# Start-up convolution taps redistributed among TensorE, the ScalarE/GpSimd pair and VectorE, with the start-up schedules adjusted to match

A Trainium2 kernel in raw Bass, reviewed for correctness before it was run.

## The reference

~~~python
import numpy as np
import jax
import jax.numpy as jnp
def _softmax(x, axis=-1):
    return jax.nn.softmax(x, axis=axis)
def _gelu(x):
    return jax.nn.gelu(x, approximate=True)
def _silu(x):
    return jax.nn.silu(x)
def _sigmoid(x):
    return jax.nn.sigmoid(x)
def _layernorm(x, axis=-1, eps=1e-05):
    m = jnp.mean(x, axis=axis, keepdims=True)
    v = jnp.var(x, axis=axis, keepdims=True)
    return (x - m) / jnp.sqrt(v + eps)
def _scatter_add(tgt, idx, src, axis=0):
    return tgt.at[idx].add(src)
def _segment_sum(src, seg, n):
    return jax.ops.segment_sum(src, seg, n)
kernel_name = 'mk_cond_resid_d2_seqx_r4_eb8187'
def setup_inputs(seed: int=0):
    np.random.seed(seed)
    _w = jnp.asarray
    def _rec_inputs():
        import jax
        import jax.numpy as jnp
        _rk = jax.random.key(seed)
        x = -0.0003929 + 0.9999 * jax.random.normal(jax.random.fold_in(_rk, 1), (16, 256, 256), jnp.float32)
        _lenS = 256 - jax.random.randint(jax.random.fold_in(_rk, 7), (16,), 0, max(1, 256 // 4) + 1, jnp.int32)
        _lenS2 = 256 - jax.random.randint(jax.random.fold_in(_rk, 8), (16,), 0, max(1, 256 // 4) + 1, jnp.int32)
        cond_1024 = 0.00061147 + 0.102565 * jax.random.normal(jax.random.fold_in(_rk, 11), (16, 256), jnp.float32)
        return (x, cond_1024)
    x, cond_1024 = _rec_inputs()
    def _L0_cond_setup():
        import jax, jax.numpy as jnp
        import numpy as np
        key = jax.random.key(seed)
        ks = jax.random.split(key, 8)
        B, L, D, N, K = (4, 1024, 256, 64, 4)
        return {'x': jax.random.normal(ks[0], (B, L, D), dtype=jnp.float32), 'conv_w': jax.random.normal(ks[1], (K, 1, D), dtype=jnp.float32) * 0.1, 'conv_b': jnp.zeros((D,), dtype=jnp.float32), 'Wp': jax.random.normal(ks[2], (D, 2 * N), dtype=jnp.float32) * (1.0 / np.sqrt(D)), 'bp': jnp.zeros((2 * N,), dtype=jnp.float32), 'Ws': jax.random.normal(ks[3], (D, N), dtype=jnp.float32) * (1.0 / np.sqrt(D)), 'bs': jnp.zeros((N,), dtype=jnp.float32), 'A_log': jax.random.normal(ks[4], (N,), dtype=jnp.float32) * 0.02, 'dt_log': jax.random.normal(ks[5], (N,), dtype=jnp.float32) * 0.02, 'Wo': jax.random.normal(ks[6], (N, D), dtype=jnp.float32) * (1.0 / np.sqrt(N)), 'bo': jnp.zeros((D,), dtype=jnp.float32)}
    _L0_cond_all = _L0_cond_setup()
    _L0_cond_in = {k: v for k, v in _L0_cond_all.items() if k in ('conv_b', 'Wp', 'bp', 'Ws', 'bs', 'A_log', 'dt_log', 'Wo', 'bo')}
    del _L0_cond_all
    def _L1_cond_setup():
        import jax, jax.numpy as jnp
        import numpy as np
        import math
        N, T, D, H = (128, 128, 256, 256)
        key = jax.random.key(seed)
        k1, k2, k3, k4 = jax.random.split(key, 4)
        x = jax.random.normal(k1, (N, T, D), dtype=jnp.float32)
        h0 = jax.random.normal(k2, (N, H), dtype=jnp.float32)
        Wx = jax.random.normal(k3, (D, H), dtype=jnp.float32) / math.sqrt(D)
        Wh = jax.random.normal(k4, (H, H), dtype=jnp.float32) / math.sqrt(H)
        b = jnp.zeros((H,), dtype=jnp.float32)
        return {'x': x, 'h0': h0, 'Wx': Wx, 'Wh': Wh, 'b': b}
    _L1_cond_all = _L1_cond_setup()
    _L1_cond_in = {k: v for k, v in _L1_cond_all.items() if k in ('Wx', 'Wh', 'b')}
    del _L1_cond_all
    return {'x': x, 'cond_1024': cond_1024, 'L0_cond_conv_b': _L0_cond_in['conv_b'], 'L0_cond_Wp': _L0_cond_in['Wp'], 'L0_cond_bp': _L0_cond_in['bp'], 'L0_cond_Ws': _L0_cond_in['Ws'], 'L0_cond_bs': _L0_cond_in['bs'], 'L0_cond_A_log': _L0_cond_in['A_log'], 'L0_cond_dt_log': _L0_cond_in['dt_log'], 'L0_cond_Wo': _L0_cond_in['Wo'], 'L0_cond_bo': _L0_cond_in['bo'], 'L1_cond_Wx': _L1_cond_in['Wx'], 'L1_cond_Wh': _L1_cond_in['Wh'], 'L1_cond_b': _L1_cond_in['b']}
def reference(x, cond_1024, L0_cond_conv_b, L0_cond_Wp, L0_cond_bp, L0_cond_Ws, L0_cond_bs, L0_cond_A_log, L0_cond_dt_log, L0_cond_Wo, L0_cond_bo, L1_cond_Wx, L1_cond_Wh, L1_cond_b):
    import jax
    import jax.numpy as jnp
    def _L0_cond_ref(x, conv_w, conv_b, Wp, bp, Ws, bs, A_log, dt_log, Wo, bo):
        import jax, jax.numpy as jnp
        import numpy as np
        B, L, D = x.shape
        K = conv_w.shape[0]
        N = Ws.shape[1]
        x_pad = jnp.pad(x, ((0, 0), (K - 1, 0), (0, 0)))
        conv = conv_b + sum((x_pad[:, k:k + L, :] * conv_w[k, 0] for k in range(K)))
        proj = conv @ Wp + bp
        B_t = jax.nn.softplus(proj[..., :N])
        C_t = jnp.tanh(proj[..., N:])
        u = x @ Ws + bs
        A = -jax.nn.softplus(A_log)
        dt = jax.nn.softplus(dt_log)
        decay = 1.0 + dt * A
        def step(state, inputs):
            u_t, b_t, c_t = inputs
            state = decay * state + dt * b_t * u_t
            return (state, c_t * state)
        init = jnp.zeros((B, N), dtype=x.dtype)
        xs = tuple((jnp.swapaxes(a, 0, 1) for a in (u, B_t, C_t)))
        _, ys = jax.lax.scan(step, init, xs, unroll=4)
        y = jnp.swapaxes(ys, 0, 1)
        return y @ Wo + bo
    def _L1_cond_ref(x, h0, Wx, Wh, b):
        import jax, jax.numpy as jnp
        import numpy as np
        import math
        N, T, D, H = (128, 128, 256, 256)
        xW = jnp.einsum('ntd,dh->nth', x, Wx) + b
        def step(h_prev, xw_t):
            h_next = jnp.tanh(h_prev @ Wh + xw_t)
            return (h_next, h_next)
        _, hs = jax.lax.scan(step, h0, jnp.swapaxes(xW, 0, 1))
        return jnp.swapaxes(hs, 0, 1)
    x = x + _L0_cond_ref(x, cond_1024[:, None, :], L0_cond_conv_b, L0_cond_Wp, L0_cond_bp, L0_cond_Ws, L0_cond_bs, L0_cond_A_log, L0_cond_dt_log, L0_cond_Wo, L0_cond_bo)
    x = x + _L1_cond_ref(x, cond_1024, L1_cond_Wx, L1_cond_Wh, L1_cond_b)
    return x
_drawn_inputs = setup_inputs
def setup_inputs(seed=0):
    import zlib
    import numpy as np
    out = dict(_drawn_inputs(seed))
    spreads = {'L0_cond_conv_b': (0.0, 0.1),
     'L0_cond_bp': (0.0, 0.1),
     'L0_cond_bs': (0.0, 0.1),
     'L0_cond_bo': (0.0, 0.1),
     'L1_cond_b': (0.0, 0.1)}
    factors = {'L0_cond_A_log': 22.436, 'L0_cond_dt_log': 8.0}
    for name, (base, spread) in spreads.items():
        noise = np.random.default_rng([zlib.crc32(name.encode()), seed]).standard_normal(out[name].shape)
        drawn = base * np.exp(spread * noise) if base else spread * noise
        out[name] = jnp.asarray(drawn.astype(out[name].dtype))
    for name, factor in factors.items():
        out[name] = (out[name] * factor).astype(out[name].dtype)
    return out
~~~

## The kernel before

This version passed the check below.

Parts that the change does not touch are left out, as marked.

~~~python
import concourse.bass as bass
from concourse import mybir
from contextlib import ExitStack
FP32 = mybir.dt.float32
BF16 = mybir.dt.bfloat16
ACT = mybir.ActivationFunctionType
ALU = mybir.AluOpType
SQUARE_SCALE = 0.5188665390014648
LOG1P = [(-0.042396362870931625, 0.8761447668075562), (-0.7386612892150879, 0.7267640233039856),
         (-1.2038626670837402, 0.11630015820264816), (0.5237411260604858, 0.29748833179473877)]
class Chunk:
    def __init__(self, lap, at):
        self.lap, self.at = lap, at
    def __add__(self, d):
        return Chunk(self.lap, self.at + d)
    def count(self, per_chunk, plus):
        v = per_chunk * self.at + plus
        return v if isinstance(self.lap, int) else self.lap * (4 * per_chunk) + v
    def laps(self, per_lap, plus=0):
        v = per_lap * (self.at // 4 + 1 + plus)
        return v if isinstance(self.lap, int) else self.lap * per_lap + v
    @property
    def slot(self):
        return self.at % 4
    @property
    def pair(self):
        return self.at % 2
def build(nc, x, cond, conv_b, Wp, bp, Ws, bs, A_log, dt_log, Wo, bo, Wx, Wh, b, out):
    B, L, D = x.shape
    N = Ws.shape[1]
    TAPS = B
    P = 128
    HALVES = D // P
    STEPS = 16
    COLS = STEPS * B
    CHUNKS = L // STEPS
    RING = 4
    HALO = (TAPS - 1) * B
    TILE_T = P // B
    TILES = COLS // P
    BH = B // 2
    POOL_TAPS = 8
    PE_TAPS = {0: (4, 6), 1: (4, 6), 2: (3, 3)}
    FIRST_POOL_TAPS = {1: (4, 4), 2: (5, 5)}
    FIRST_LOOPED, LAPS = 1, 3
    assert CHUNKS == FIRST_LOOPED + RING * LAPS + 3 and 2 * N == P and TILES == 2 and HALVES == 2
    ctx = ExitStack()
    with ctx:
        def sb(name, shape, dt=FP32):
            return ctx.enter_context(nc.sbuf_tensor(name, shape, dt))
        def sem(name):
            return ctx.enter_context(nc.semaphore(name))
        MOST = max(max(taps) for taps in PE_TAPS.values())
        Wp_sb = sb("Wp_sb", [P, HALVES, 2 * N])
        Ws_sb = sb("Ws_sb", [P, HALVES, N])
        Wx_sb = sb("Wx_sb", [P, HALVES, D])
        Wh_sb = sb("Wh_sb", [P, HALVES, D])
        Wh_rest = sb("Wh_rest", [P, HALVES, D])
        Wh_parts = sb("Wh_parts", [P, 3, HALVES, D], BF16)
        diagonals = sb("diagonals", [P, HALVES, MOST, P])
        Wo_bo = sb("Wo_bo", [N + 1, D])
        Wo_boT = sb("Wo_boT", [P, HALVES, N + 1])
        Wox = sb("Wox", [N + 1, D])
        b_row = sb("b_row", [N + 1, D])
        cond_rows = sb("cond_rows", [B + 1, D])
        bp_row = sb("bp_row", [1, 2 * N])
        n_rows = sb("n_rows", [3, N])
        columns = sb("columns", [P, HALVES * (TAPS + 1) + 4])
        taps = columns[:, 0:HALVES * (TAPS + 1)].rearrange("p (h k) -> p h k", h=HALVES)
        conv_bT = taps[:, :, TAPS]
        after = HALVES * (TAPS + 1)
        bp_col = columns[:, after:after + 1]
        bs_col = columns[:, after + 1:after + 2]
        logs = columns[:, after + 2:after + 4]
        warm = sb("warm", [P, len(LOG1P)])
        logs_abs = sb("logs_abs", [P, 2])
        logs_exp = sb("logs_exp", [P, 2])
        logs_squares = sb("logs_squares", [P, len(LOG1P), 2])
        logs_sp = sb("logs_sp", [P, 2])
        dt_A = sb("dt_A", [P, 1])
        decay = sb("decay", [P, 1])
        decays = sb("decays", [P, BH, STEPS])
        ident = sb("ident", [P, P])
        x_rows = sb("x_rows", [P, RING, TILES, D])
        x_again = sb("x_again", [P, RING, TILES, D])
        xT = sb("xT", [P, HALVES, HALO + RING * COLS])
        products = sb("products", [P, 4, COLS])
        pool_conv = sb("pool_conv", [P, 2, HALVES, COLS])
        conv = sb("conv", [P, 2, HALVES, COLS])
        z_abs = sb("z_abs", [P, BH, STEPS])
        z_exp = sb("z_exp", [P, BH, STEPS])
        z_squares = sb("z_squares", [P, len(LOG1P), BH, STEPS])
        z_relu = sb("z_relu", [P, BH, STEPS])
        shifts = sb("shifts", [P, len(LOG1P)])
        u_sb = sb("u_sb", [P, BH, STEPS])
        c_tanh = sb("c_tanh", [P, BH, STEPS])
        drive = sb("drive", [P, BH, STEPS])
        state = sb("state", [P, 2, BH, STEPS])
        yT = sb("yT", [N + 1, RING, COLS])
        hT = sb("hT", [P, RING, HALVES, COLS])
        h_rest = sb("h_rest", [P, 2, HALVES, B])
        h_last = sb("h_last", [P, 2, HALVES, B], BF16)
        out_rows = sb("out_rows", [P, RING, D])
        BANK = 512
        psum = ctx.enter_context(nc.psum_tensor("psum", [P, 8 * BANK], FP32))
        rec_ps = [psum[:, 2 * q * BANK:2 * (q + 1) * BANK].rearrange("p (m n) -> p m n", m=HALVES)
                  for q in range(2)]
        xt_ps, proj_ps, *out_ps = [psum[:, q * BANK:(q + 1) * BANK] for q in range(4, 8)]
        w_in = {n: sem("in_" + n) for n in ("Wp", "Ws", "Wx", "Wh", "Wo", "bo", "b", "cond", "conv_b", "vectors")}
        rows_in = [sem(f"rows_in{r}") for r in range(RING)]
        again_in = [sem(f"again_in{r}") for r in range(RING)]
        cleared = sem("cleared")
        ident_ready = sem("ident_ready")
        taps_ps_ready = sem("taps_ps_ready")
        vectors_ps_ready = sem("vectors_ps_ready")
        vectors_ready = sem("vectors_ready")
        shifts_ready = sem("shifts_ready")
        diagonals_ready = sem("diagonals_ready")
        diagonal_sums = sem("diagonal_sums")
        act_warm = sem("act_warm")
        taps_ready = sem("taps_ready")
        h0_ready = sem("h0_ready")
        WoT_ps_ready = sem("WoT_ps_ready")
        WoT_ready = sem("WoT_ready")
        Wox_ps_ready = sem("Wox_ps_ready")
        Wox_copied = sem("Wox_copied")
        Wox_ready = sem("Wox_ready")
        split = sem("split")
        consts = sem("consts")
        logs_act = sem("logs_act")
        xt_ps_ready = sem("xt_ps_ready")
        xt_ready = sem("xt_ready")
        halo_ready = sem("halo_ready")
        pool_step = sem("pool_step")
        product_ready = sem("product_ready")
        pool_base = [sem(f"pool_base{h}") for h in range(HALVES)]
        conv_step = [sem(f"conv_step{h}") for h in range(HALVES)]
        conv_ready = [sem(f"conv_ready{h}") for h in range(HALVES)]
        proj_ready = sem("proj_ready")
# ... lines 140 to 156 left out
        SPLITS = 4
        CLEARED = 4
        FIRST_AT = dict(project=3, transposes=0, evacuate=2, absolutes=5, exponential=6, squares={7: (0, 1), 8: (2, 3)},
                        relus=9, inputs=10, tanhs=11,
                        tail={7: (0,), 8: (1,), 9: (2,), 10: (3, 4), 11: (5, 6), 12: (7, 8), 13: (9,)})
        USUAL_AT = dict(project=0, transposes=4, evacuate=6, absolutes=2, exponential=3,
                        squares={4: (0,), 5: (1,), 6: (2,), 7: (3,)}, relus=8, inputs=9, tanhs=10,
                        tail={5: (0,), 6: (1,), 7: (2,), 8: (3,), 9: (4,), 10: (5,), 11: (6, 7), 12: (8, 9)})
        CARRIED = 7
        CHAIN = len(LOG1P) + 4
# ... lines 167 to 174 left out
        PRODUCTS = HALVES * POOL_TAPS
        SUMS = HALVES * (POOL_TAPS - 1)
        FIRST_SUMS = sum(FIRST_POOL_TAPS[1]) + sum(FIRST_POOL_TAPS[2])
        def is_early(c):
            return isinstance(c.lap, int) and c.at in FIRST_POOL_TAPS
        def sums_before(c, h, k):
            if is_early(c):
                first = sum(FIRST_POOL_TAPS[1]) * (c.at - 1) + sum(FIRST_POOL_TAPS[c.at][:h]) + k - PE_TAPS[c.at][h]
                return lambda plus: first + plus
            return lambda plus: (c + -3).count(SUMS, FIRST_SUMS + h * (POOL_TAPS - 1) + k - 1 + plus)
        def product_slot(c, h, k):
            return sums_before(Chunk(0, c.at), h, k)(0) % 4
        def dve_first(c, h):
            return PE_TAPS[c.at][h] + FIRST_POOL_TAPS[c.at][h] if is_early(c) else POOL_TAPS
        def dve_taps_before(c, h, k):
            steps = [TAPS - PE_TAPS[0][h]] + [TAPS - dve_first(Chunk(0, n), h) - 1 for n in FIRST_POOL_TAPS]
            if is_early(c):
                return sum(steps[:c.at]) + k - dve_first(c, h)
# ... lines 193 to 230 left out
        def _(pool):
# ... lines 232 to 253 left out
            for h in range(HALVES):
                n = max(PE_TAPS[c][h] for c in PE_TAPS)
                pool.tensor_tensor(diagonals[:, h, 0:n, :], ident[:, :].unsqueeze(1).broadcast_to([P, n, P]),
                                   taps[:, h, 0:n].unsqueeze(2).broadcast_to([P, n, P]),
# ... lines 258 to 262 left out
            pool.tensor_tensor(Wh_parts[:, 2, :, :], Wh_rest[:, :, :], Wh_parts[:, 1, :, :], ALU.subtract).then_inc(split, 1)
            for n in FIRST_POOL_TAPS:
                for h in range(HALVES):
                    for k in range(FIRST_POOL_TAPS[n][h]):
                        add_taps(Chunk(0, n), h, PE_TAPS[n][h] + k, PE_TAPS[n][h])
            def window(c, w):
                if exists(w, 3):
# ... lines 270 to 277 left out
        def _(act):
# ... lines 279 to 294 left out
                act.wait_ge(xt_ready, c.count(HALVES, h + 1))
                end = HALO + COLS * RING
                nc.scalar.activation(xT[:, h, 0:HALO], xT[:, h, end - HALO:end], ACT.Copy).then_inc(halo_ready, 1)
            def from_diagonals(n, h):
                act.wait_ge(diagonal_sums, n * HALVES + h + 1)
                nc.scalar.activation(pool_conv[:, n % 2, h, :], rec_ps[1][:, h, (n - 1) * COLS:n * COLS], ACT.Identity,
                                     bias=conv_bT[:, h:h + 1]).then_inc(pool_base[h], 1)
            def multiply(c, h, k):
                at = HALO + COLS * c.slot + (k - TAPS + 1) * B
                src = xT[:, h, at:at + COLS]
                weight = taps[:, h, k:k + 1]
                if k == 0:
                    act.wait_ge(xt_ready, c.count(HALVES, h + 1))
                    if c.slot == 0 and c.at >= RING:
                        act.wait_ge(halo_ready, c.laps(HALVES, -1))
                    act.wait_ge(conv_ready[h], c.count(1, -1))
                    nc.scalar.activation(pool_conv[:, c.pair, h, :], src, ACT.Identity, scale=weight,
                                         bias=conv_bT[:, h:h + 1]).then_inc(pool_base[h], 1)
                    return
                if is_early(c) and k == PE_TAPS[c.at][h]:
                    act.wait_ge(xt_ready, c.count(HALVES, h + 1))
                if not (c.at == 1 and is_early(c) and sums_before(c, h, k)(0) < 4):
                    act.wait_ge(pool_step, sums_before(c, h, k)(-3))
                nc.scalar.activation(products[:, product_slot(c, h, k), :], src, ACT.Copy,
                                     scale=weight).then_inc(product_ready, 1)
            FIRST_PRODUCTS = [(n, h, PE_TAPS[n][h] + k) for n in FIRST_POOL_TAPS for h in range(HALVES)
                              for k in range(FIRST_POOL_TAPS[n][h])]
            FIRST_PRODUCTS += [(3, i // POOL_TAPS, i % POOL_TAPS) for i in range(PRODUCTS - CARRIED)]
            def multiply_first(first, end):
                for n, h, k in FIRST_PRODUCTS[first:end]:
                    multiply(Chunk(0, n), h, k)
            def absolutes(c):
                act.wait_ge(proj_ready, c.count(1, 1))
                if c.at >= 1:
                    act.wait_ge(y_ready, c.count(2, 0))
                for half, rows in packed:
                    nc.scalar.activation(z_abs[rows, :, :], unpacked(proj_ps[0:N, 0:COLS], half), ACT.Abs,
                                         bias=bp_col[0:N, :]).then_inc(abs_ready, 1)
            def exponential(c):
                act.wait_ge(abs_ready, c.count(2, 2))
                nc.scalar.activation(z_exp[:, :, :], z_abs[:, :, :], ACT.Exp, scale=-1.0).then_inc(exp_ready, 1)
            def squares(c, factors):
                if 0 in factors:
                    act.wait_ge(exp_ready, c.count(1, 1))
                for i in factors:
                    nc.scalar.activation(z_squares[:, i, :, :], z_exp[:, :, :], ACT.Square, scale=SQUARE_SCALE,
                                         bias=shifts[:, i:i + 1]).then_inc(squares_ready, 1)
            def relus(c):
                for half, rows in packed:
                    nc.scalar.activation(z_relu[rows, :, :], unpacked(proj_ps[0:N, 0:COLS], half), ACT.Relu,
                                         bias=bp_col[0:N, :]).then_inc(relu_ready, 1)
            def inputs(c):
                for half, rows in packed:
                    nc.scalar.activation(u_sb[rows, :, :], unpacked(proj_ps[0:N, COLS:2 * COLS], half),
                                         ACT.Identity, bias=bs_col[0:N, :]).then_inc(u_ready, 1)
            def tanhs(c):
                for half, rows in packed:
                    last = nc.scalar.activation(c_tanh[rows, :, :], unpacked(proj_ps[N:P, 0:COLS], half),
                                                ACT.Tanh, bias=bp_col[N:P, :])
                    last.then_inc(tanh_ready, 1)
            evacuate(Chunk(0, 0), 0)
            evacuate(Chunk(0, 0), 1)
            act.wait_ge(taps_ready, 1)
            nc.scalar.activation(hT[:, RING - 1, :, COLS - B:COLS], taps[:, :, 0:TAPS], ACT.Copy).then_inc(h_ready, 1)
            evacuate(Chunk(0, 1), 0)
            evacuate(Chunk(0, 1), 1)
            act.wait_ge(vectors_ps_ready, 1)
            nc.scalar.activation(columns[:, after:], out_ps[1][:, 0:4], ACT.Copy).then_inc(vectors_ready, 1)
            act.wait_ge(vectors_ready, 1)
            nc.scalar.activation(logs_abs[:, :], logs, ACT.Abs).then_inc(logs_act, 1)
            act.wait_ge(logs_act, 1)
            nc.scalar.activation(logs_exp[:, :], logs_abs[:, :], ACT.Exp, scale=-1.0).then_inc(logs_act, 1)
            act.wait_ge(logs_act, 2)
            for i in range(len(LOG1P)):
                nc.scalar.activation(logs_squares[:, i, :], logs_exp[:, :], ACT.Square, scale=SQUARE_SCALE,
                                     bias=shifts[:, i:i + 1]).then_inc(logs_act, 1)
            act.wait_ge(WoT_ps_ready, 1)
            nc.scalar.activation(Wo_boT[:, :, :], out_ps[1][:, 4:4 + HALVES * (N + 1)].rearrange("p (k n) -> p k n", k=HALVES),
                                 ACT.Copy).then_inc(WoT_ready, 1)
            inputs(Chunk(0, 0))
            act.wait_ge(w_in["Wh"], 16)
            nc.scalar.activation(Wh_parts[:, 0, :, :], Wh_sb[:, :, :], ACT.Copy).then_inc(split, 1)
            multiply_first(0, 4)
            act.wait_ge(split, 2)
            nc.scalar.activation(Wh_parts[:, 1, :, :], Wh_rest[:, :, :], ACT.Copy).then_inc(split, 1)
            from_diagonals(1, 0)
            absolutes(Chunk(0, 0))
            exponential(Chunk(0, 0))
            squares(Chunk(0, 0), (0, 1, 2, 3))
            relus(Chunk(0, 0))
            multiply_first(4, 5)
            from_diagonals(1, 1)
            evacuate(Chunk(0, 2), 0)
            evacuate(Chunk(0, 2), 1)
            tanhs(Chunk(0, 0))
            multiply_first(5, 8)
            act.wait_ge(Wox_ps_ready, 1)
            nc.scalar.activation(Wox[:, :], out_ps[0][0:N + 1, 0:D], ACT.Copy).then_inc(Wox_copied, 1)
            multiply_first(8, 10)
            from_diagonals(2, 0)
            multiply_first(10, 11)
            from_diagonals(2, 1)
            multiply_first(11, 12)
            FIRST_PRODUCTS_AT = [2, 2, 1, 1, 1, 1, 1, 1, 1, 1, 1, 1, 1, 0, 0, 0]
            BEFORE = 12
            assert BEFORE + sum(FIRST_PRODUCTS_AT) == len(FIRST_PRODUCTS)
            def window(c, w):
                for s in range(STEPS):
                    act.wait_ge(mm_ready, c.count(STEPS, s + 1))
                    cols = slice(s * B, (s + 1) * B)
                    nc.scalar.activation(hT[:, c.slot, :, cols], rec_ps[c.pair][:, :, cols], ACT.Tanh).then_inc(h_ready, 1)
                    at = FIRST_AT if w == 0 else USUAL_AT
                    if exists(w, 1):
                        n = c + 1
                        if s == at["absolutes"]:
                            absolutes(n)
                        if s == at["exponential"]:
                            exponential(n)
                        squares(n, at["squares"].get(s, ()))
                        if s == at["relus"]:
                            relus(n)
                        if s == at["inputs"]:
                            inputs(n)
                        if s == at["tanhs"]:
                            tanhs(n)
                    if w == 0:
                        multiply_first(BEFORE + sum(FIRST_PRODUCTS_AT[:s]), BEFORE + sum(FIRST_PRODUCTS_AT[:s + 1]))
                    elif exists(w, 2) and s < CARRIED - 1:
                        for i in range(PRODUCTS - CARRIED + (s + 1 if s else 0), PRODUCTS - CARRIED + s + 2):
                            multiply(c + 2, i // POOL_TAPS, i % POOL_TAPS)
                    if exists(w, 3):
                        if s - at["evacuate"] in (0, 1):
                            evacuate(c + 3, s - at["evacuate"])
                        if w != 0 and s >= CARRIED:
                            multiply(c + 3, (s - CARRIED) // POOL_TAPS, (s - CARRIED) % POOL_TAPS)
                        if (c + 3).slot == RING - 1 and s in (14, 15):
                            history(c + 3, s - 14)
                    if exists(w, -1) and s == 11:
                        store(c + -1, 1)
                    if exists(w, -1) and s == 1:
                        store(c + -1, 0)
            windows(act, window)
            store(Chunk(0, CHUNKS - 1), 0)
            store(Chunk(0, CHUNKS - 1), 1)
        @block.tensor
        def _(pe):
            def transposes(c, j):
                if j == 0:
                    pe.wait_ge(rows_in[c.slot], c.laps(16 * TILES))
                    if c.at >= 1:
                        pe.wait_ge(xt_ready, c.count(HALVES, 0))
                for h in range(HALVES):
                    last = nc.tensor.transpose(xt_ps[:, h * COLS + j * P:h * COLS + (j + 1) * P],
                                               x_rows[:, c.slot, j, h * P:(h + 1) * P], ident[:, :])
                if j == TILES - 1:
                    last.then_inc(xt_ps_ready, 1)
            def xT_of(c, h):
                first = HALO + COLS * c.slot
                return xT[:, h, first:first + COLS]
            def diagonal_taps(n, h):
                pe.wait_ge(diagonals_ready, h + 1)
                pe.wait_ge(xt_ready, n * HALVES + h + 1)
                if n > 1:
                    pe.wait_ge(pool_base[h], n - 1)
                sums = out_ps[0][:, h * COLS:(h + 1) * COLS] if n == 0 else rec_ps[1][:, h, (n - 1) * COLS:n * COLS]
                for k in reversed(range(PE_TAPS[n][h])):
                    back = (TAPS - 1 - k) * B
                    first = back if n == 0 else 0
                    at = HALO + n * COLS - back
                    last = nc.tensor.matmul(sums[:, first:], diagonals[:, h, k, :], xT[:, h, at + first:at + COLS],
                                            start=k == PE_TAPS[n][h] - 1, stop=k == 0, skip_group_check=True)
                last.then_inc(diagonal_sums, 1)
            def inputs(c, k):
                if k == 0 and c.at >= 1:
                    pe.wait_ge(tanh_ready, c.count(2, 0))
                pe.wait_ge(xt_ready, c.count(HALVES, k + 1))
                nc.tensor.matmul(proj_ps[0:N, COLS:2 * COLS], Ws_sb[:, k, :], xT_of(c, k),
                                 start=k == 0, stop=k == HALVES - 1)
            def project(c, k):
                if k == 0 and c.at == 0 and isinstance(c.lap, int):
                    pe.wait_ge(u_ready, 2)
                pe.wait_ge(conv_ready[k], c.count(1, 1))
                last = nc.tensor.matmul(proj_ps[:, 0:COLS], Wp_sb[:, k, :], conv[:, c.pair, k, :],
                                        start=k == 0, stop=k == HALVES - 1)
                if k == HALVES - 1:
                    last.then_inc(proj_ready, 1)
            ALL, MAIN, REST = slice(0, 256), slice(0, 216), slice(216, 256)
            def drive_x(c, m, k, cols=ALL, start=None):
                if c.at == 1 and isinstance(c.lap, int) and k == 0:
                    pe.wait_ge(pool_base[m], 2)
                nc.tensor.matmul(rec_ps[c.pair][:, m, cols], Wx_sb[:, k, m * P:(m + 1) * P], xT_of(c, k)[:, cols],
                                 start=k == 0 if start is None else start, stop=False, skip_group_check=True)
            def drive_y(c, m):
                if m == 0:
                    pe.wait_ge(y_ready, c.count(2, 2))
                nc.tensor.matmul(rec_ps[c.pair][:, m, 0:COLS], Wox[:, m * P:(m + 1) * P], yT[:, c.slot, :],
                                 start=False, stop=False, skip_group_check=True)
            def out_y(c, j, cols=ALL):
                nc.tensor.matmul(out_ps[j][:, cols], yT[:, c.slot, j * P:(j + 1) * P], Wo_bo[:, cols],
# ... lines 494 to 579 left out
            DRIVE_X_AT = (6, 7, 8, 9)
# ... lines 581 to 628 left out
        def _(dve):
# ... lines 630 to 648 left out
            def add_diagonal(h):
                first = (TAPS - PE_TAPS[0][h]) * B
                acc = conv[:, 0, h, first:COLS]
                dve.wait_ge(diagonal_sums, HALVES)
                dve.wait_ge(conv_step[h], TAPS - PE_TAPS[0][h])
                nc.vector.tensor_tensor(acc, out_ps[0][:, h * COLS + first:(h + 1) * COLS], acc,
                                        ALU.add).then_inc(conv_ready[h], 1)
# ... lines 656 to 659 left out
                weight = taps[:, h, k:k + 1]
                if k == dve_first(c, h):
                    if c.slot == 0 and c.at >= RING:
                        dve.wait_ge(halo_ready, c.laps(HALVES, -1))
                    dve.wait_ge(pool_step, sums_before(c, h, k - 1)(1))
                    so_far = pool_conv[:, c.pair, h, :]
                else:
                    dve.wait_ge(conv_step[h], dve_taps_before(c, h, k))
                    so_far = acc
                ins = nc.vector.scalar_tensor_tensor(out=acc, in0=src, scalar=weight, in1=so_far,
                                                     op0=ALU.mult, op1=ALU.add)
                ins.then_inc(conv_ready[h] if k == TAPS - 1 else conv_step[h], 1)
            def tail(c, i):
                n = len(LOG1P)
                s_now, s_old = state[:, c.pair, :, :], state[:, 1 - c.pair, :, :]
                if 0 < i <= CHAIN:
                    dve.wait_ge(tail_step, c.count(CHAIN, i))
                if i < n:
                    dve.wait_ge(squares_ready, c.count(n, i + 1))
                    so_far = drive if i else z_exp
                    nc.vector.scalar_tensor_tensor(out=drive[:, :, :], in0=z_squares[:, i, :, :], scalar=LOG1P[i][1],
                                                   in1=so_far[:, :, :], op0=ALU.add, op1=ALU.mult).then_inc(tail_step, 1)
                elif i == n:
                    dve.wait_ge(relu_ready, c.count(2, 2))
                    nc.vector.tensor_tensor(drive[:, :, :], drive[:, :, :], z_relu[:, :, :], ALU.add).then_inc(tail_step, 1)
                elif i == n + 1:
                    dve.wait_ge(u_ready, c.count(2, 2))
                    nc.vector.tensor_tensor(drive[:, :, :], drive[:, :, :], u_sb[:, :, :], ALU.mult).then_inc(tail_step, 1)
                elif i == n + 2:
                    nc.vector.scalar_tensor_tensor(out=drive[:, :, 0], in0=s_old[:, :, STEPS - 1], scalar=decay[:, :],
                                                   in1=drive[:, :, 0], op0=ALU.mult, op1=ALU.add).then_inc(tail_step, 1)
                elif i == n + 3:
                    nc.vector.tensor_tensor_scan(s_now.rearrange("p b t -> p (b t)"),
                                                 decays[:, :, :].rearrange("p b t -> p (b t)"),
                                                 drive[:, :, :].rearrange("p b t -> p (b t)"),
                                                 0.0, ALU.mult, ALU.add).then_inc(tail_step, 1)
                else:
                    half = i - CHAIN
                    rows = packed[half][1]
                    if half == 0:
                        dve.wait_ge(tanh_ready, c.count(2, 2))
                    nc.vector.scalar_tensor_tensor(out=unpacked(yT[0:N, c.slot, :], half), in0=c_tanh[rows, :, :],
                                                   scalar=logs_sp[rows, 1:2], in1=s_now[rows, :, :],
                                                   op0=ALU.mult, op1=ALU.mult).then_inc(y_ready, 1)
            TAIL = CHAIN + 2
            def state_parts(g, h, q):
                dve.wait_ge(h_ready, g)
                rest = h_rest[:, q, :, :]
                nc.vector.tensor_tensor(rest, h, h.bitcast(BF16)[:, :, 1::2], ALU.subtract).then_inc(rest_ready, 1)
                dve.wait_ge(rest_ready, g)
                nc.vector.tensor_tensor(h_last[:, q, :, :], rest, rest.bitcast(BF16)[:, :, 1::2],
                                        ALU.subtract).then_inc(last_ready, 1)
            def add_x(c, j):
                k = 2 * c.pair + j
                dve.wait_ge(out_ps_ready, c.count(TILES, j + 1))
                if j == 0:
                    dve.wait_ge(again_in[c.slot], c.laps(16 * TILES))
                dve.wait_ge(stored[k], stores_before(c))
                nc.vector.tensor_tensor(out_rows[:, k, :], out_ps[j][:, 0:D], x_again[:, c.slot, j, :],
                                        ALU.add).then_inc(out_ready, 1)
            dve.wait_ge(taps_ready, 1)
            dve.wait_ge(cleared, CLEARED)
            n_factors = len(LOG1P)
            def set_up(i):
                if i:
                    dve.wait_ge(consts, i)
                if i < n_factors:
                    dve.wait_ge(logs_act, i + 3)
                    so_far = logs_sp if i else logs_exp
                    ins = nc.vector.scalar_tensor_tensor(out=logs_sp[:, :], in0=logs_squares[:, i, :], scalar=LOG1P[i][1],
                                                         in1=so_far[:, :], op0=ALU.add, op1=ALU.mult)
                elif i == n_factors:
                    ins = nc.vector.scalar_tensor_tensor(out=logs_sp[:, :], in0=logs, scalar=0.0, in1=logs_sp[:, :],
                                                         op0=ALU.max, op1=ALU.add)
                elif i == n_factors + 1:
                    ins = nc.vector.tensor_tensor(dt_A[:, :], logs_sp[:, 0:1], logs_sp[:, 1:2], ALU.mult)
                elif i == n_factors + 2:
                    ins = nc.vector.tensor_scalar(decay[:, :], dt_A[:, :], -1.0, 1.0, ALU.mult, ALU.add)
                elif i == n_factors + 3:
                    ins = nc.vector.tensor_scalar(decays[:, :, :], decays[:, :, :], decay[:, :], None, ALU.mult)
                ins.then_inc(consts, 1)
            SET_UP = n_factors + 4
            for k in reversed(range(min(PE_TAPS[0]), TAPS)):
                for h in range(HALVES):
                    if k >= PE_TAPS[0][h]:
                        first_taps(h, k)
            for h in reversed(range(HALVES)):
                add_diagonal(h)
            dve.wait_ge(vectors_ready, 1)
            for i in range(SET_UP):
                set_up(i)
            dve.wait_ge(consts, SET_UP)
            state_parts(1, hT[:, RING - 1, :, COLS - B:COLS], 0)
            a, b_taps, c_taps, d_taps = [[(n, h, k) for k in range(dve_first(Chunk(0, n), h), TAPS)]
                                         for n in FIRST_POOL_TAPS for h in range(HALVES)]
            FIRST_TAPS = a + b_taps + c_taps[:3]
            for i in range(5):
                FIRST_TAPS += [c_taps[3 + i], d_taps[i]]
            FIRST_TAPS += d_taps[5:]
            IN_TAIL = 4
            FIRST_TAPS_AT = [9, 2, 2, 2, 1, 1, 2, 2, 1, 1, 1, 1, 1, 1, 0, 2, 1]
            assert sum(FIRST_TAPS_AT) == len(FIRST_TAPS)
            for i in range(TAIL):
                tail(Chunk(0, 0), i)
                if 1 <= i <= IN_TAIL:
                    taps_of(Chunk(0, 1), *FIRST_TAPS[i - 1][1:])
            dve.wait_ge(Wox_copied, 1)
            dve.wait_ge(w_in["b"], 16)
            nc.vector.tensor_tensor(Wox[N:N + 1, :], Wox[N:N + 1, :], b_row[N:N + 1, :], ALU.add).then_inc(Wox_ready, 1)
            for n, h, k in FIRST_TAPS[IN_TAIL:FIRST_TAPS_AT[0]]:
                taps_of(Chunk(0, n), h, k)
            TAPS_AT = [(1, 0)] * 7 + [(0, 1)] * 5 + [(0, 0), (0, 1), (1, 1), (0, 1)]
            assert [sum(n[h] for n in TAPS_AT) for h in range(HALVES)] == [TAPS - POOL_TAPS] * HALVES
            def window(c, w):
                tap = [POOL_TAPS] * HALVES
                for s in range(STEPS):
                    state_parts(c.count(STEPS, s + 2), hT[:, c.slot, :, s * B:(s + 1) * B], (s + 1) % 2)
                    steps_of_tail = (FIRST_AT if w == 0 else USUAL_AT)["tail"].get(s, ()) if exists(w, 1) else ()
                    for i in steps_of_tail[:1]:
                        tail(c + 1, i)
                    if w == 0:
                        for n, h, k in FIRST_TAPS[sum(FIRST_TAPS_AT[:s + 1]):sum(FIRST_TAPS_AT[:s + 2])]:
                            taps_of(Chunk(0, n), h, k)
                    elif exists(w, 2):
                        for h in range(HALVES):
                            for _ in range(TAPS_AT[s][h]):
                                taps_of(c + 2, h, tap[h])
                                tap[h] += 1
                    for i in steps_of_tail[1:]:
                        tail(c + 1, i)
                    if exists(w, -1) and s == 4:
                        add_x(c + -1, 1)
                    if s == (15 if w == 0 else 13):
                        add_x(c, 0)
            windows(dve, window)
            add_x(Chunk(0, CHUNKS - 1), 1)
def kernel(x, cond_1024, L0_cond_conv_b, L0_cond_Wp, L0_cond_bp, L0_cond_Ws, L0_cond_bs, L0_cond_A_log,
           L0_cond_dt_log, L0_cond_Wo, L0_cond_bo, L1_cond_Wx, L1_cond_Wh, L1_cond_b):
    import numpy as np
    import concourse.bacc as bacc
    from concourse.bass_utils import run_bass_kernel_spmd
    given = dict(x=x, cond=cond_1024, conv_b=L0_cond_conv_b, Wp=L0_cond_Wp, bp=L0_cond_bp, Ws=L0_cond_Ws,
                 bs=L0_cond_bs, A_log=L0_cond_A_log, dt_log=L0_cond_dt_log, Wo=L0_cond_Wo, bo=L0_cond_bo,
                 Wx=L1_cond_Wx, Wh=L1_cond_Wh, b=L1_cond_b)
    nc = bacc.Bacc("TRN2", target_bir_lowering=False, num_devices=1)
    arrays, args = {}, {}
    for name, a in given.items():
        a = np.ascontiguousarray(a)
        arrays[f"in_{name}"] = a
        args[name] = nc.dram_tensor(f"in_{name}", a.shape, mybir.dt.from_np(a.dtype), kind="ExternalInput").ap()
    args["out"] = nc.dram_tensor("out_dram", x.shape, FP32, kind="ExternalOutput").ap()
    build(nc, **args)
    r = run_bass_kernel_spmd(nc, [arrays], core_ids=[0])
    return r.results[0]["out_dram"]
~~~

## The change

The first chunks' 16-tap convolution is shared by TensorE (diagonal matmuls), ScalarE products summed by GpSimd, and VectorE multiply-adds. This version lowers `PE_TAPS` for chunks 0 and 1 to four taps per half. It also lowers chunk 1's first pool share from four taps to two, so VectorE takes two more taps per half there. The product and tap lists get shorter or longer accordingly, and `multiply_first`, `FIRST_PRODUCTS_AT`, `FIRST_TAPS` and `FIRST_TAPS_AT` are re-cut so that everything is still issued in the prologue and window 0.

~~~diff
--- before.py
+++ after.py
@@ -39,10 +39,10 @@
     TILE_T = P // B
     TILES = COLS // P
     BH = B // 2
     POOL_TAPS = 8
-    PE_TAPS = {0: (4, 6), 1: (4, 6), 2: (3, 3)}
-    FIRST_POOL_TAPS = {1: (4, 4), 2: (5, 5)}
+    PE_TAPS = {0: (4, 4), 1: (4, 4), 2: (3, 3)}
+    FIRST_POOL_TAPS = {1: (2, 4), 2: (5, 5)}
     FIRST_LOOPED, LAPS = 1, 3
     assert CHUNKS == FIRST_LOOPED + RING * LAPS + 3 and 2 * N == P and TILES == 2 and HALVES == 2
     ctx = ExitStack()
     with ctx:
@@ -386,17 +386,17 @@
             from_diagonals(1, 1)
             evacuate(Chunk(0, 2), 0)
             evacuate(Chunk(0, 2), 1)
             tanhs(Chunk(0, 0))
-            multiply_first(5, 8)
+            multiply_first(5, 7)
             act.wait_ge(Wox_ps_ready, 1)
             nc.scalar.activation(Wox[:, :], out_ps[0][0:N + 1, 0:D], ACT.Copy).then_inc(Wox_copied, 1)
-            multiply_first(8, 10)
+            multiply_first(7, 10)
             from_diagonals(2, 0)
             multiply_first(10, 11)
             from_diagonals(2, 1)
             multiply_first(11, 12)
-            FIRST_PRODUCTS_AT = [2, 2, 1, 1, 1, 1, 1, 1, 1, 1, 1, 1, 1, 0, 0, 0]
+            FIRST_PRODUCTS_AT = [2, 2, 1, 1, 1, 1, 1, 1, 1, 1, 1, 0, 0, 0, 0, 0]
             BEFORE = 12
             assert BEFORE + sum(FIRST_PRODUCTS_AT) == len(FIRST_PRODUCTS)
             def window(c, w):
                 for s in range(STEPS):
@@ -751,14 +751,14 @@
             dve.wait_ge(consts, SET_UP)
             state_parts(1, hT[:, RING - 1, :, COLS - B:COLS], 0)
             a, b_taps, c_taps, d_taps = [[(n, h, k) for k in range(dve_first(Chunk(0, n), h), TAPS)]
                                          for n in FIRST_POOL_TAPS for h in range(HALVES)]
-            FIRST_TAPS = a + b_taps + c_taps[:3]
-            for i in range(5):
-                FIRST_TAPS += [c_taps[3 + i], d_taps[i]]
-            FIRST_TAPS += d_taps[5:]
+            FIRST_TAPS = a + b_taps + c_taps[:1]
+            for i in range(7):
+                FIRST_TAPS += [c_taps[1 + i], d_taps[i]]
+            FIRST_TAPS += d_taps[7:]
             IN_TAIL = 4
-            FIRST_TAPS_AT = [9, 2, 2, 2, 1, 1, 2, 2, 1, 1, 1, 1, 1, 1, 0, 2, 1]
+            FIRST_TAPS_AT = [11, 2, 2, 2, 2, 2, 2, 2, 1, 1, 1, 1, 1, 1, 0, 2, 1]
             assert sum(FIRST_TAPS_AT) == len(FIRST_TAPS)
             for i in range(TAIL):
                 tail(Chunk(0, 0), i)
                 if 1 <= i <= IN_TAIL:
~~~

## The check

The check is the build for the chip, then a run in the instruction-level simulator with its race detector on. The run must end, and the outputs must be finite and agree with the reference within bounds. The ways it can end:

A. it passes
B. a data race: two accesses to the same memory (SBUF, PSUM or DRAM) that nothing orders, a PSUM bank conflict among them
C. a semaphore race: a wait that different increments can meet, or an increment or clear that is not ordered with a wait and can change what the wait sees
D. deadlock or hang: instructions wait on each other for ever, whether the build finds the cycle, the simulator stops, or the run times out
E. NaN or inf turns up in an output or on the way
F. wrong values: finite, but they differ from the reference by more than the check allows
G. a read of memory that was never written or still holds another tile's data, or an access out of bounds
H. the build refuses the kernel: no space, an operand or instruction that the hardware rules do not allow, or a check of the builder such as low-precision accumulation
I. the chip stops the program with an error

## The review, before the run

**Counts derived from the tables.** `FIRST_SUMS` goes from 18 to 16. Chunk 1 owns sums 0–1 (half 0) and 2–5 (half 1), chunk 2 owns 6–15, and chunk 3 starts at 16. Slots `% 4` stay consistent because a lap adds 56.
- `FIRST_PRODUCTS` has 2+4+5+5+9 = 25 entries, and `BEFORE + sum(FIRST_PRODUCTS_AT)` is 12+13 = 25, so the assert holds.
- `FIRST_TAPS` has 10+8+8+8 = 34 entries, and `FIRST_TAPS_AT` sums to 34 over 17 entries.

**Chunk 0 diagonals.** With four taps, TensorE writes columns 192–255 of each half, and k=3 with `start` covers the widest range. `add_diagonal` reads from `(TAPS - PE_TAPS[0][h]) * B` = 192, so it reads no unwritten PSUM. It waits `conv_step[h]` ≥ 12, and 12 `first_taps` run per half. `MOST` drops to 4, which matches the four diagonals built.

**conv_step.** Chunk 1 half 0 starts at tap 6 and adds 9 steps; half 1 starts at tap 8 and adds 7. `dve_taps_before` derives both from the tables.

**Prologue product slots.** Product i waits `pool_step` ≥ i−3.
- Product 6 is now (2,0,3). It comes after `evacuate(Chunk(0, 2), …)` and needs sum 2, whose base comes from `from_diagonals(1, 1)`, already issued.
- Product 9 needs sum 5, the last sum of chunk 1.
- Product 10 needs sum 6, the first of chunk 2 half 0. `from_diagonals(2, 0)` stands just before it.
- Product 11 needs sum 7.

These are all satisfiable, and no slot is rewritten early.

**Window 0 on ScalarE.** This is the place that deserves the least trust. The list is two entries shorter, but `FIRST_PRODUCTS_AT` keeps its head `[2, 2, 1, 1, …]` and loses its ones at the tail. Every chunk 3 product therefore moves two entries earlier.
- s=0 issues entries 12 and 13, s=1 issues 14 and 15, and s=2 issues entry 16.
- Entry 16 is now (3, 0, 0). Before the change (3, 0, 0) was entry 18 and came at s=4.

`multiply(Chunk(0, 3), 0, 0)` takes the `k == 0` branch: `act.wait_ge(xt_ready, c.count(HALVES, h + 1))`, which is `xt_ready` ≥ 2·3+1 = 7. The prologue evacuates chunks 0, 1 and 2, which gives 6 at two increments per chunk. The seventh comes from `evacuate(c + 3, s - at["evacuate"])` with `FIRST_AT` `evacuate=2`, also at s=2. In the body of `window`, `multiply_first(...)` stands before the `if exists(w, 3)` block that holds the evacuation.

ScalarE runs its own stream in order. It blocks on a value that only its own later instruction would produce, and it never gets there. The evacuation body is not shown, but it is called only from ScalarE's program, and every shown `xt_ready` threshold fits two increments per chunk.

The other engines then stall. No further `h_ready` tanh is issued after step 2, so VectorE's `state_parts` and then TensorE's recurrence wait for ever. Under the old schedule evacuations at s=2 and s=3 preceded the product at s=4, which is why that version ran.

**VectorE order.** (1,1,15), entry 17, moves from s=2 to s=3, the same step as `project=3` on TensorE. Whether that alone is safe depends on where the unshown TensorE window puts `project` relative to step 3's matmuls. The stall above comes a step earlier.

**Races and values.** `pool_conv` for chunk 3 half 0 is guarded by `conv_ready[h]` ≥ 2. Before the stall, every re-cut access keeps a table-derived wait. The tap partition still covers 16 taps per half (4+2+10, 4+4+8, 3+5+8), so values would be right if the program ran on.

Chances: A 2%, B 1%, C 0.5%, D 94%, E 0.5%, F 0.5%, G 0.5%, H 0.5%, I 0.5%.

Forecast: D

## The result

The version deadlocked.

~~~text
DeadlockException: Deadlock detected!
simulate(): machine quiescent with 52 timeline(s) still parked — deadlock:
  core 0 I-105: parked on SemWait { wait: SyncWait { sync_type: semaphore, id: 163, ant_name: Some("out_ready"), wait_mode: sem_ge_reg, wait_value: None, wait_reg: Some("SP_tmp_102") }, receive_overhead_ns: 0 }
  core 0 I-1844: parked on DeviceAcquire { device: Engine { engine: PE, component: WAIT_STAGE }, role: OTHER, parts: DeviceParts { mask: 65535, mode: 0 } }
  core 0 I-1844: parked on SemWait { wait: SyncWait { sync_type: semaphore, id: 159, ant_name: Some("h_ready"), wait_mode: sem_ge_imm, wait_value: Some(5), wait_reg: None }, receive_overhead_ns: 29 }
  core 0 I-1845: parked on DeviceAcquire { device: Engine { engine: PE, component: WAIT_STAGE }, role: OTHER, parts: DeviceParts { mask: 65535, mode: 0 } }
  core 0 I-1846: parked on DeviceAcquire { device: Engine { engine: PE, component: WAIT_STAGE }, role: OTHER, parts: DeviceParts { mask: 65535, mode: 0 } }
  core 0 I-1847: parked on DeviceAcquire { device: Engine { engine: PE, component: WAIT_STAGE }, role: OTHER, parts: DeviceParts { mask: 65535, mode: 0 } }
  core 0 I-1848: parked on DeviceAcquire { device: Engine { engine: PE, component: WAIT_STAGE }, role: OTHER, parts: DeviceParts { mask: 65535, mode: 0 } }
  core 0 I-1849: parked on DeviceAcquire { device: Engine { engine: PE, component: WAIT_STAGE }, role: OTHER, parts: DeviceParts { mask: 65535, mode: 0 } }
  core 0 I-1850: parked on DeviceAcquire { device: Engine { engine: PE, component: WAIT_STAGE }, role: OTHER, parts: DeviceParts { mask: 65535, mode: 0 } }
  core 0 I-1851: parked on DeviceAcquire { device: Engine { engine: PE, component: WAIT_STAGE }, role: OTHER, parts: DeviceParts { mask: 65535, mode: 0 } }
  core 0 I-1860: parked on DeviceAcquire { device: Engine { engine: PE, component: WAIT_STAGE }, role: OTHER, parts: DeviceParts { mask:
~~~

## The repair

A later version passed the same check. Against the failing version:

~~~diff
--- before.py
+++ after.py
@@ -389,19 +389,19 @@
             tanhs(Chunk(0, 0))
             multiply_first(5, 7)
             act.wait_ge(Wox_ps_ready, 1)
             nc.scalar.activation(Wox[:, :], out_ps[0][0:N + 1, 0:D], ACT.Copy).then_inc(Wox_copied, 1)
             multiply_first(7, 10)
             from_diagonals(2, 0)
             multiply_first(10, 11)
             from_diagonals(2, 1)
             multiply_first(11, 12)
-            FIRST_PRODUCTS_AT = [2, 2, 1, 1, 1, 1, 1, 1, 1, 1, 1, 0, 0, 0, 0, 0]
+            FIRST_PRODUCTS_AT = [2, 2, 0, 1, 1, 1, 1, 1, 1, 1, 1, 1, 0, 0, 0, 0]
             BEFORE = 12
             assert BEFORE + sum(FIRST_PRODUCTS_AT) == len(FIRST_PRODUCTS)
             def window(c, w):
                 for s in range(STEPS):
                     act.wait_ge(mm_ready, c.count(STEPS, s + 1))
                     cols = slice(s * B, (s + 1) * B)
                     nc.scalar.activation(hT[:, c.slot, :, cols], rec_ps[c.pair][:, :, cols], ACT.Tanh).then_inc(h_ready, 1)
                     at = FIRST_AT if w == 0 else USUAL_AT
                     if exists(w, 1):
~~~

## Why

The fault is in the re-cut ScalarE schedule for window 0:

`FIRST_PRODUCTS_AT = [2, 2, 1, 1, 1, 1, 1, 1, 1, 1, 1, 0, 0, 0, 0, 0]`

The change shortens the pool shares of chunk 1 from 4+4 to 2+4. The entries ahead of chunk 3 in `FIRST_PRODUCTS` therefore fall from 18 to 16, and the entry for chunk 3, half 0, tap 0 moves from index 18 to index 16. The prologue still issues entries 0–11. Window 0 then issues 12 and 13 at s=0, 14 and 15 at s=1, and 16 at s=2. In the version before, index 18 was issued at s=4.

That entry takes the `k == 0` branch of `multiply` and waits `act.wait_ge(xt_ready, c.count(HALVES, h + 1))`, which is 2·3+1 = 7. The prologue evacuates chunks 0, 1 and 2, two halves each, which gives 6. The seventh increment belongs to `evacuate(c + 3, s - at["evacuate"])`, and with `evacuate=2` it also comes at s=2.

Code order inside s=2 of ScalarE's `window` is as follows:
1. The tanh that increments `h_ready`.
2. `multiply_first(...)`, which holds the wait for 7. This is the waiter.
3. The `if exists(w, 3)` block with `evacuate`, which gives the seventh increment. This is the holder.

The waiter stands ahead of the holder in one instruction stream, so ScalarE waits for its own later instruction.

The tool's line fits this. `h_ready` gets one increment from the prologue copy of the initial state and one per step. After the tanh of s=2 it stands at 4. The fifth would come from the tanh of s=3, which ScalarE never reaches. A TensorE instruction is parked on `h_ready` with `wait_value: Some(5)`, and the other TensorE entries queue at its wait stage. The wait on `out_ready` also follows, since no output row can be finished.

The repair changes one line, to `[2, 2, 0, 1, 1, 1, 1, 1, 1, 1, 1, 1, 0, 0, 0, 0]`. The sum is still 13. Entry 16 now comes at s=3, after `evacuate(Chunk 3, 0)` at s=2, so 7 is reachable. Entry 24, which is chunk 3, half 1, tap 0, needs 8 and comes at s=11, well after the second evacuation at s=3. This cures the order and does not hide anything from the checker. The semaphores and waits are unchanged.

`PE_TAPS`, `FIRST_POOL_TAPS`, the `multiply_first` cuts, `FIRST_TAPS` and `FIRST_TAPS_AT` all stand unchanged in the version that passed. The smaller pool share made the re-cut necessary, but those lines are sound. The assert on the list length could not help: it checks the total, not the step at which an entry falls. Issuing `evacuate` ahead of `multiply_first` within a step should also break the wait; this was not run.

The printed message is cut off before any ScalarE entry, and the bodies of `evacuate` and of the TensorE window are left out. That `evacuate` increments `xt_ready` once per half, and from ScalarE alone, is therefore read from its callers and thresholds. The one-line repair supports it strongly.

## On a chip

It would hang on a chip as well: the program itself puts a wait ahead of the increment that must meet it, in one engine's stream. The Trainium skill, in "Debugging Trainium Hangs", names an unsatisfiable set of semaphore waits as a cause of kernel hangs, and its PSUM page describes ScalarE's queue as strict FIFO. No chip run is shown.

## The review in hindsight

The review was right about both the letter and the cause. The deciding step was to turn `FIRST_PRODUCTS_AT` back into list entries step by step ("s=2 issues entry 16. Entry 16 is now (3, 0, 0)"). It then set the threshold 7 against the six increments of the prologue. It also compared the order of calls within one step: "`multiply_first(...)` stands before the `if exists(w, 3)` block that holds the evacuation." Comparing step numbers alone would have found both at s=2 and left the matter open.

It was open about `evacuate` being left out and tested the assumption against the other `xt_ready` thresholds.

Its second doubt, entry 17 of `FIRST_TAPS` moving to s=3 beside `project=3`, was left open for want of the TensorE window. The version that passed keeps `FIRST_TAPS_AT` unchanged, so that move is harmless.

## What to carry to other kernels

When a work list is shortened or lengthened and issued by a table of counts per step, expand the table and find the new step of every entry that has a wait of its own. A sum check shows that the counts add up to the length of the list, not at which step an entry falls. For each such entry, name the instruction that brings the semaphore to the waited value; if it is in the same engine's stream, compare the order of calls within the step and not only the step numbers.
